# Two transformer blocks: distance attention, rotary softmax attention, routed expert layers

A Trainium2 kernel in raw Bass, and a series of changes to it. Each change is traced through the code, then its result is given.

The kernel runs two blocks over 2048 tokens, each an attention followed by a layer of 64 routed experts, with the residual stream kept in X in SBUF. The PE, Scalar, Pool, Vector and DMA-issuing streams are written separately and are ordered by named semaphores; seven meeting points counted on s_phase, which all five streams pass, divide the work into phases. In samples_a and samples_b the PE works on score units of 1024 columns, and slots such as those of xr, rr and wr are freed by counts such as s_pv and s_bpv. PSUM is one tensor of eight banks that each phase assigns anew. The expert phases loop over 32 pairs of experts in four token steps, with double-buffered weights that Pool splits into high and low parts.

## The inputs

The reference program's inputs, by name, type and shape:

~~~text
L0_attn_a_x: float32 [8, 256, 128]
L0_attn_a_Wq: float32 [128, 128]
L0_attn_a_Wk: float32 [128, 128]
L0_attn_a_Wv: float32 [128, 128]
L0_attn_a_Wo: float32 [128, 128]
L0_attn_b_qkv_w: float32 [384, 128]
L0_attn_b_qkv_b: float32 [384]
L0_attn_b_proj_w: float32 [128, 128]
L0_attn_b_proj_b: float32 [128]
L0_ffn_router_w: float32 [64, 128]
L0_ffn_e_bias: float32 [64]
L0_ffn_Wg: float32 [64, 128, 64]
L0_ffn_Wu: float32 [64, 128, 64]
L0_ffn_Wd: float32 [64, 64, 128]
L0_ffn_SWg: float32 [128, 128]
L0_ffn_SWu: float32 [128, 128]
L0_ffn_SWd: float32 [128, 128]
~~~

## The kernel

This version passes the check below. Parts that the changes do not touch are left out, as marked.

~~~python
from contextlib import ExitStack
import concourse.bass as bass
from concourse import mybir
F32 = mybir.dt.float32
F32R = mybir.dt.float32r
ALU = mybir.AluOpType
ACT = mybir.ActivationFunctionType
AX_X = mybir.AxisListType.X
P = 128
B, N = 8, 256
T = B * N
TILES = T // P
H, HD = 16, 8
E, I = 64, 64
PAIRS = E // 2
GROUPS = 4
GT = T // GROUPS
GTILES = GT // P
LT = 2 * GTILES
UNITS = H // 2
CHUNKS = H // 4
MT = N // P
UC = 2 * MT * N
VW = 32
VH = HD + 1
VB = H * VH + VW - VH + 1
R_MAX = 1e6
R_OVER = float(2 ** 20)
A_MOST = 1e12
BIG = float(2 ** 100)
FF_TOK = 512
FF_STEPS = T // FF_TOK
SCALE_B = HD ** -0.5
AHEAD = UNITS + 3
CR_GRP, CR_SCR = 2, 16
CR_WS, CR_HL, CR_H, CR_YD = 1, 2, 1, FF_STEPS
ROUTE_SCALE = 2.5
C_ID, C_HS, C_ROT, C_COS, C_SIN, C_END = 0, 128, 144, 272, 784, 1296
# ... lines 39 to 41 left out
    def do(self, ins):
        ins.then_inc(self.sem, 1)
        self.n += 1
    def sync(self):
        self.eng.wait_ge(self.sem, self.n)
def hybrid(nc, x, consts, wA, wB, bqk, brow, rwT, wexp, out):
    ctx = ExitStack()
    def sem(name):
        return ctx.enter_context(nc.semaphore(name))
    c_d = nc.dram_tensor("routing_coefficients", [E, T], F32, kind="Internal").ap()
    with ctx:
        def keep(name, shape, dt=F32):
            return ctx.enter_context(nc.sbuf_tensor(name, shape, dt))
        X = keep("X", [P, TILES, P])
# ... lines 56 to 67 left out
        S_QH, S_QL, S_KH, S_KL = range(4)
# ... lines 69 to 73 left out
        ps = ctx.enter_context(nc.psum_tensor("ps", [P, 8 * 512], F32))
        def bank(n, k=1):
            return ps[:, 512 * n:512 * (n + k)]
        with ExitStack() as att:
            def sb(name, shape, dt=F32):
                return att.enter_context(nc.sbuf_tensor(name, shape, dt))
# ... lines 80 to 82 left out
            with ExitStack() as att_a:
                def sa(name, shape, dt=F32):
                    return att_a.enter_context(nc.sbuf_tensor(name, shape, dt))
                gk = sa("gk", [P, CHUNKS, T], F32R)
                gq = sa("gq", [P, T], F32R)
                with ExitStack() as pre:
                    def sp_(name, shape, dt=F32):
                        return pre.enter_context(nc.sbuf_tensor(name, shape, dt))
# ... lines 91 to 101 left out
                    kh = [sp_(f"kh{g}", [P, GT], F32R) for g in range(2)]
                    kl = [sp_(f"kl{g}", [P, GT], F32R) for g in range(2)]
                    tab = [sp_(f"tab{g}", [P, 2 * GTILES * H, 8], F32R) for g in range(2)]
                    tabT = [sp_(f"tabT{k}", [P, GT], F32R) for k in range(2)]
                    an = sp_("an", [P, 2 * GTILES * H])
                    an_abs = sp_("an_abs", [P, 2 * GTILES * H])
                    an_rec = sp_("an_rec", [P, 2 * GTILES * H])
                    an_cls = sp_("an_cls", [P, 2 * GTILES * H, 2])
                    an_hl = sp_("an_hl", [P, 2 * GTILES * H, 2], F32R)
                XR, RR = 4, 4
                xr = sa("xr", [P, XR, 2 * UC])
                rr = sa("rr", [P, RR, 2 * UC])
                osb = sa("osb", [P, CHUNKS, N])
                rden = sa("rden", [P, MT, H])
                otok = sa("otok", [P, MT, P])
                oT = sa("oT", [P, N])
            with ExitStack() as att_b:
                def sb_(name, shape, dt=F32):
                    return att_b.enter_context(nc.sbuf_tensor(name, shape, dt))
# ... lines 121 to 125 left out
                with ExitStack() as pre_b:
                    def pb_(name, shape, dt=F32):
                        return pre_b.enter_context(nc.sbuf_tensor(name, shape, dt))
# ... lines 129 to 152 left out
        with ExitStack() as ffn:
            def sb(name, shape, dt=F32):
                return ffn.enter_context(nc.sbuf_tensor(name, shape, dt))
            xh = sb("xh", [P, T], F32R)
            xl = sb("xl", [P, T], F32R)
            wraw = [sb(f"wraw{s}", [P, 3 * P]) for s in range(2)]
            whi = [sb(f"whi{s}", [P, 3 * P], F32R) for s in range(2)]
            wlo = [sb(f"wlo{s}", [P, 3 * P], F32R) for s in range(2)]
            zr = sb("zr", [P, FF_TOK], F32R)
            one_s = sb("one_s", [P, FF_TOK])
            cT = [sb(f"cT{g}", [E, GT]) for g in range(2)]
            with ExitStack() as rtr:
                def sr(name, shape, dt=F32):
                    return rtr.enter_context(nc.sbuf_tensor(name, shape, dt))
                def two(name, shape, dt=F32):
                    return [sr(f"{name}{g}", shape, dt) for g in range(2)]
                f_xn = two("f_xn", [P, GTILES, P])
                f_xT = two("f_xT", [P, GT])
                sc = sr("sc", [P, LT, E])
                sfc = sr("sfc", [P, LT, E])
# ... lines 173 to 177 left out
                gr = sr("gr", [P, LT, 12])
                gm = sr("gm", [P, LT, 8])
                mk = sr("mk", [P, LT, E])
                k8 = sr("k8", [P, LT, 8])
                mr = sr("mr", [P, LT, E])
                wsel = sr("wsel", [P, LT, E])
                wsum = sr("wsum", [P, LT])
                wrec = sr("wrec", [P, LT])
                coef = sr("coef", [P, LT, E])
            cbc = [sb(f"cbc{s}", [P, T]) for s in range(2)]
            sg = [sb(f"sg{s}", [P, FF_TOK]) for s in range(2)]
            h1 = [sb(f"h1{s}", [P, FF_TOK]) for s in range(2)]
            hf = [sb(f"hf{s}", [P, FF_TOK]) for s in range(2)]
            hh = [sb(f"hh{s}", [P, FF_TOK], F32R) for s in range(4)]
            hl = [sb(f"hl{s}", [P, FF_TOK], F32R) for s in range(4)]
            yT = sb("yT", [P, T])
        s_x = [sem(f"x_group_loaded{g}") for g in range(GROUPS)]
        s_id = sem("identity_loaded")
        s_wa = sem("a_weights_loaded")
        s_in = sem("late_inputs_loaded")
        s_bin = sem("b_inputs_loaded")
        s_out = sem("output_stored")
        s_phase = sem("phase_done")
        s_mark = sem("wait_carrier")
        s_eps = sem("eps_ready")
        s_blk = sem("blocks_ready")
        s_sel = sem("selectors_ready")
        s_wn = sem("natural_weights_ready")
        s_vone = sem("v_ones_ready")
        s_stat = sem("stats_ready")
        s_std = sem("std_ready")
        s_xn = sem("xn_ready")
        s_xnT = sem("xnT_in_psum")
# ... lines 211 to 236 left out
        s_oP = sem("o_token_major_in_psum")
        s_on = sem("o_normalised")
        s_oT = sem("oT_in_psum")
        s_oTs = sem("oT_ready")
        s_wo = sem("projection_in_psum")
        s_ores = sem("attention_added")
        s_pbx = sem("projection_bias_added")
        s_whi = sem("expert_weight_highs_ready")
        s_perm = sem("permutations_ready")
        s_sgn = sem("rotation_signs_ready")
        s_nat = sem("rope_tables_in_psum")
        s_natc = sem("rope_tables_ready")
        s_p1 = sem("q_rope_parts_in_psum")
        s_p2 = sem("k_rope_parts_in_psum")
        s_u = sem("rope_products_ready")
        s_rope = sem("rope_ready")
        s_s1 = sem("b_scores_in_psum")
        s_mx = sem("b_max_read")
        s_ms = sem("b_max_split_ready")
# ... lines 256 to 294 left out
        def meet(eng, n):
            eng.sem_inc(s_phase, 1)
            eng.wait_ge(s_phase, 5 * n)
# ... lines 298 to 372 left out
        def _(pe):
            def mm(o, l, r, start=True, stop=True, **kw):
                return pe.matmul(o, l, r, start=start, stop=stop, **kw)
# ... lines 376 to 446 left out
            def prepare_a():
                project_a(0)
                norms_a(0)
                for g in range(GROUPS):
                    if g + 1 < GROUPS:
                        project_a(g + 1)
                        norms_a(g + 1)
                    select_a(g)
# ... lines 455 to 481 left out
            def pv_a(s, c):
                C = CHUNKS * s + c
# ... lines 484 to 500 left out
            def o_projected(s):
                pe.wait_ge(s_oTs, s + 1)
                for m in range(MT):
                    last = mm(bank(7)[:, m * P:(m + 1) * P], oT[:, m * P:(m + 1) * P], wa[:, 3 * P:4 * P])
                last.then_inc(s_wo, 1)
            def samples_a():
                diff(0)
                recip(0)
                for s in range(B + 2):
                    for u in range(UNITS):
                        U = s * UNITS + u
                        if U + 1 < B * UNITS:
                            diff(U + 1)
                            recip(U + 1)
                        if 1 <= s <= B:
                            if u in (0, 1):
                                pv_a(s - 1, u)
                            elif u in (4, 5):
                                pv_a(s - 1, u - 2)
                        if 2 <= s:
                            if u == 2:
                                o_token_major(s - 2)
                            elif u == 5:
                                o_transposed(s - 2)
                            elif u == 7:
                                o_projected(s - 2)
            def rope_tables():
                pe.wait_ge(s_perm, 1)
                mm(bank(5), perm[:, 0, :], cstb[:, C_COS:C_COS + GT])
                mm(bank(6), perm[:, 0, :], cstb[:, C_SIN:C_SIN + GT])
                for r in range(2):
                    last = mm(bank(7)[:, 2 * r:2 * r + 2], perm[:, r, :], bqk_s[:, :])
                last.then_inc(s_nat, 1)
            def project_b(g):
                G = GROUPS + g
                pe.wait_ge(s_xn, G + 1)
                if g >= 1:
                    pe.wait_ge(s_u, 2 * g)
                for t in range(GTILES):
                    last = pe.transpose(bank(0)[:, t * P:(t + 1) * P], b_xn[g % 2][:, t, :], ident)
                last.then_inc(s_xnT, 1)
                if g >= 1:
                    pe.wait_ge(s_vc, G)
                pe.wait_ge(s_xT, G + 1)
                if g == 0:
                    pe.wait_ge(s_wn, 3)
                mm(bank(1), w2[:, 0, 0, :], b_xT[g % 2][:, :])
                mm(bank(2), w2[:, 0, 1, :], b_xT[g % 2][:, :]).then_inc(s_p1, 1)
                mm(bank(3), w2[:, 1, 0, :], b_xT[g % 2][:, :])
                mm(bank(0), w2[:, 1, 1, :], b_xT[g % 2][:, :]).then_inc(s_p2, 1)
                pe.wait_ge(s_u, 2 * g + 1)
                for t in range(GTILES):
                    last = mm(bank(1)[:, t * P:(t + 1) * P], b_xT[g % 2][:, t * P:(t + 1) * P], wb[:, 2 * P:3 * P])
                last.then_inc(s_v, 1)
            def select_b(g):
# ... lines 556 to 559 left out
                L0, R0 = 4 * GROUPS + 2 * g, 3 * GROUPS + 2 * g
                pe.wait_ge(s_outL, L0)
                select_half(0, q_steps)
                pe.wait_ge(s_outR, R0)
                select_half(1, q_steps)
                pe.wait_ge(s_outL, L0 + 1)
                select_half(0, k_steps)
                pe.wait_ge(s_outR, R0 + 1)
                select_half(1, k_steps)
            def prepare_b():
                rope_tables()
                project_b(0)
                pe.wait_ge(s_natc, 2)
                for g in range(GROUPS):
                    if g + 1 < GROUPS:
                        project_b(g + 1)
                    select_b(g)
# ... lines 577 to 609 left out
            def pv_b(s, c):
                C = CHUNKS * s + c
# ... lines 612 to 615 left out
            def samples_b():
                for U in range(AHEAD):
                    b_scores(U)
                    if U == UNITS - 1:
                        b_max_rows(0)
                for U in range(B * UNITS):
                    b_shifted(U)
                    V = U + AHEAD
                    if V < B * UNITS:
                        b_scores(V)
                        if V % UNITS == UNITS - 1:
                            b_max_rows(V // UNITS)
                    if U % 2 == 1 and U >= 3:
                        pv_b((U - 3) // UNITS, (U - 3) % UNITS // 2)
                pv_b(B - 1, CHUNKS - 1)
# ... lines 631 to 679 left out
            def prepare_f(f):
                if f == 0:
                    pe.wait_ge(s_in, 16 * 4)
                logits(f, 0)
                coefs_transposed(f, 0)
                logits(f, 1)
                coefs_transposed(f, 1)
                pe.wait_ge(s_z, f + 1)
                for c in range(FF_STEPS):
                    if c == 3:
                        pe.wait_ge(s_ch, lap(f, 1, 0) + CR_GRP)
                    mm(bank(c), zr[:, 0:P], zr[:, :], start=True, stop=False, skip_group_check=True)
# ... lines 692 to 755 left out
        def _(act):
            st = Steps(act, s_act)
            def norm_std(stage, g):
                act.wait_ge(s_stat, GROUPS * stage + g + 1)
                act.activation(std[g][:, :], mv[g][:, :, 1], ACT.Sqrt, bias=eps_s[:, 0:1]).then_inc(s_std, 1)
            def project_a(g):
                act.wait_ge(s_xnT, g + 1)
# ... lines 763 to 766 left out
                act.activation(sqq[:, :], bank(1), ACT.Square)
                act.activation(sqk[:, :], bank(2), ACT.Square, scale=-0.5).then_inc(s_sq, 1)
                act.activation(qh[g % 2][:, :], bank(1), ACT.Copy)
                act.activation(kh[g % 2][:, :], bank(2), ACT.Copy).then_inc(s_hi, 1)
                act.wait_ge(s_v, g + 1)
                if g == 0:
                    act.wait_ge(s_vone, 1)
                act.activation(vt[:, g * GTILES:(g + 1) * GTILES, 0:H * VH]
                               .rearrange("p t (h c) -> p t h c", c=VH)[:, :, :, 0:HD],
                               bank(3).rearrange("p (t h d) -> p t h d", t=GTILES, d=HD), ACT.Copy).then_inc(s_vc, 1)
            def select_a(g):
# ... lines 778 to 780 left out
                act.wait_ge(s_selL, 4 * g + 1)
                act.activation(qt[:, 0:2, gtok(g)], left, ACT.Identity, bias=qbias[:, 0:1]).then_inc(s_outL, 1)
                act.wait_ge(s_selL, 4 * g + 2)
                act.activation(kt[:, 0:2, gtok(g)], left, ACT.Identity, bias=kbias[:, 0:1]).then_inc(s_outL, 1)
                act.wait_ge(s_selL, 4 * g + 3)
                act.activation(gk[:, 0:2, gtok(g)], left, ACT.Copy).then_inc(s_outL, 1)
                act.wait_ge(s_selL, 4 * g + 4)
                act.activation(gq[:, gtok(g)], bank(4), ACT.Copy).then_inc(s_outL, 1)
            def prepare_a():
                act.wait_ge(s_eps, 1)
                for g in range(GROUPS):
                    norm_std(0, g)
                project_a(0)
                act.wait_ge(s_blk, 1)
                for g in range(GROUPS):
                    if g + 1 < GROUPS:
                        project_a(g + 1)
                    select_a(g)
            def samples_a():
                for half in range(2 * B):
                    even, odd = 2 * half, 2 * half + 1
                    e, o = rr[:, even % RR, :], rr[:, odd % RR, :]
                    act.wait_ge(s_X, 2 * (even + 1))
                    if even >= RR:
                        act.wait_ge(s_pv, even - RR + 1)
                    act.activation(e, xr[:, even % XR, :], ACT.Sqrt, bias=one_c[:, 0:1])
                    act.activation(xr[:, even % XR, :], xr[:, even % XR, :], ACT.Sqrt).then_inc(s_R, 1)
                    act.wait_ge(s_P, half + 1)
                    act.activation(o, o, ACT.Sqrt).then_inc(s_R, 1)
                    act.preload_act_table_set("natural_log_exp_and_others")
                    act.wait_ge(s_S, even + 1)
                    st.do(act.activation(e, e, ACT.Ln))
                    act.wait_ge(s_S, odd + 1)
                    st.do(act.activation(o, o, ACT.Ln, scale=2.0, bias=one_c[:, 0:1]))
                    act.wait_ge(s_act, st.n - 1)
                    act.activation(e, e, ACT.Exp, scale=-2.0).then_inc(s_W, 1)
                    st.sync()
                    act.activation(o, o, ACT.Exp, scale=-1.0).then_inc(s_W, 1)
            def rope_tables():
                act.wait_ge(s_nat, 1)
                act.wait_ge(s_sgn, 1)
                act.activation(cos_s[:, :], bank(5), ACT.Copy)
                act.activation(sin_s[:, :], bank(6), ACT.Copy, scale=sgn[:, 0:1]).then_inc(s_natc, 1)
            def project_b(g):
                G = GROUPS + g
                act.wait_ge(s_xnT, G + 1)
                act.activation(b_xT[g % 2][:, :], bank(0), ACT.Copy).then_inc(s_xT, 1)
            def highs_b(g):
                for k, hi in enumerate((b_qh, b_kh)):
                    act.wait_ge(s_rope, 2 * g + k + 1)
                    last = act.activation(hi[g % 2][:, :], rope[k][:, :], ACT.Copy)
                last.then_inc(s_hi, 1)
            def select_b(g):
                left = bank(4, 2).rearrange("p (c n) -> p c n", c=2)
                act.wait_ge(s_selL, 4 * GROUPS + 2 * g + 1)
                act.activation(qt[:, 0:2, gtok(g)], left, ACT.Copy).then_inc(s_outL, 1)
                act.wait_ge(s_selL, 4 * GROUPS + 2 * g + 2)
                act.activation(kt[:, 0:2, gtok(g)], left, ACT.Identity, bias=kbias[:, 0:1]).then_inc(s_outL, 1)
            def prepare_b():
                for g in range(GROUPS):
                    norm_std(1, g)
                project_b(0)
                rope_tables()
                for g in range(GROUPS):
                    if g + 1 < GROUPS:
                        project_b(g + 1)
                    highs_b(g)
                    select_b(g)
            def samples_b():
                def copy_out(s):
                    act.wait_ge(s_bpv, CHUNKS * (s + 1))
                    act.activation(o_all[:, :, tok(s)], bank(6, 2).rearrange("p (c n) -> p c n", c=CHUNKS), ACT.Copy
                                   ).then_inc(s_bev, 1)
                for U in range(B * UNITS):
                    C = U // 2
                    act.wait_ge(s_s2, U + 1)
                    if C >= CHUNKS:
                        act.wait_ge(s_bpv, C - CHUNKS + 1)
                    act.activation(wr[:, C % CHUNKS, U % 2 * UC:(U % 2 + 1) * UC], bank(2 + 2 * (U % 2), 2), ACT.Exp,
                                   scale=SCALE_B).then_inc(s_e, 1)
                    if U >= UNITS and U % UNITS == 2:
                        copy_out(U // UNITS - 1)
                copy_out(B - 1)
            def o_of_b():
                for c in range(CHUNKS):
                    act.wait_ge(s_oT, B + c + 1)
                    act.activation(b_oT[c % 2][:, :], bank(4 * (c % 2) + 2), ACT.Copy).then_inc(s_oTs, 1)
# ... lines 868 to 881 left out
            def coef_copies(f, i):
                for g in range(2):
                    act.wait_ge(s_cT, lap(f, i, g))
                    act.wait_ge(s_cst[g], 16 * (2 * f + i) + CR_SCR)
                    act.activation(cT[g][:, :], bank(4 * g + 3)[0:E, :], ACT.Copy).then_inc(s_ch, 1)
            def prepare_f(f):
                f_norm_std(f, 0)
                f_norm_copy(f, 0)
                f_norm_std(f, 1)
                scores(f, 0)
                coef_copies(f, 0)
                f_norm_copy(f, 1)
                scores(f, 1)
                coef_copies(f, 1)
            def experts(f):
                s0 = (PAIRS + 1) * FF_STEPS * f
                def silu(n, c, sg_used):
                    act.wait_ge(s_g, n + 1)
                    if sg_used is not None:
                        act.wait_ge(s_h1, sg_used)
                    act.activation(sg[c % 2][:, :], bank(4 + 2 * (c % 2)), ACT.Silu).then_inc(s_sg, 1)
                def high(n, c):
                    act.wait_ge(s_h, n + CR_H)
                    act.wait_ge(s_yd, n - FF_STEPS + CR_YD)
                    act.activation(hh[c][:, :], hf[c % 2][:, :], ACT.Copy).then_inc(s_hh, 1)
                for c in range(FF_STEPS):
                    silu(s0 + c, c, s0 + c - 1 if s0 + c >= 2 else None)
                    if c >= 1:
                        high(s0 + c, c - 1)
                with act.Fori(0, PAIRS // 2) as i:
                    for s in range(2):
                        for c in range(FF_STEPS):
                            n = i * (2 * FF_STEPS) + (s0 + (s + 1) * FF_STEPS + c)
                            silu(n, c, n - 1)
                            high(n, (c - 1) % FF_STEPS)
                end = s0 + (PAIRS + 1) * FF_STEPS
                high(end, FF_STEPS - 1)
                for c in range(FF_STEPS):
                    act.wait_ge(s_yd, end - (FF_STEPS - 1 - c) + CR_YD)
                    act.activation(yT[:, c * FF_TOK:(c + 1) * FF_TOK], bank(c), ACT.Copy).then_inc(s_yT, 1)
                act.wait_ge(s_yT, FF_STEPS * (f + 1))
            act.sem_inc(s_ch, CR_GRP)
            prepare_a()
            act.wait_ge(s_outL, 4 * GROUPS)
            meet(act, 1)
            samples_a()
            act.wait_ge(s_W, CHUNKS * B)
            meet(act, 2)
            prepare_f(0)
            act.wait_ge(s_ch, GROUPS + CR_GRP)
            meet(act, 3)
            experts(0)
            meet(act, 4)
            prepare_b()
            act.wait_ge(s_outL, 6 * GROUPS)
            meet(act, 5)
            samples_b()
            o_of_b()
            act.wait_ge(s_oTs, B + CHUNKS)
            meet(act, 6)
            prepare_f(1)
            act.wait_ge(s_ch, 2 * GROUPS + CR_GRP)
            meet(act, 7)
            experts(1)
        @block.gpsimd
        def _(pool):
            def natural(w):
                return w.rearrange("p (u g d) -> p g d u", g=2, d=HD)
            def stacked(w):
                return w.rearrange("p (g d u) -> p g d u", g=2, d=HD)
            def selectors():
# ... lines 953 to 971 left out
                pool.tensor_scalar(to_k[:, :, :, 6:7], of_k[:, :, :, 5:6], R_OVER, None, ALU.mult)
                pool.tensor_scalar(to_k[:, :, :, 7:8], of_k[:, :, :, 4:5], R_OVER, None, ALU.mult).then_inc(s_sel, 1)
                pool.wait_ge(s_blk, 1)
                twice = blk[:, :, :].unsqueeze(2).broadcast_to([P, 4, 2, HD])
# ... lines 976 to 980 left out
                pool.tensor_copy(nsel[:, 0, :, 24:26], blk[:, :, 6:8])
                pool.tensor_copy(nsel[:, 1, :, 26:28], blk[:, :, 6:8]).then_inc(s_sel, 1)
            def prepare_a():
                pool.memset(one_c[:, :], 1.0)
                pool.wait_ge(s_wa, 16)
                pool.tensor_copy(natural(wn[:, 0:P]), stacked(wa[:, 0:P])).then_inc(s_wn, 1)
                pool.tensor_scalar(natural(wn[:, P:2 * P]), stacked(wa[:, P:2 * P]), -2.0, None, ALU.mult
                                   ).then_inc(s_wn, 1)
                selectors()
                pool.memset(vt[:, :, :], 1.0).then_inc(s_vone, 1)
            def samples_a():
                for C in range(CHUNKS * B):
                    pool.wait_ge(s_R, C + 1)
                    pool.tensor_tensor(rr[:, C % RR, :], xr[:, C % XR, :], rr[:, C % RR, :], ALU.add).then_inc(s_S, 1)
            def prepare_b():
                def other_half(w, e):
                    return w.rearrange("p k (h e i) -> p k h e i", e=2, i=HD // 2)[:, :, :, e, :]
                pool.wait_ge(s_bin, 16 * 4)
                pool.tensor_copy(natural(perm[:, 0, :]), stacked(ident)).then_inc(s_pool, 1)
                for k in range(2):
                    last = pool.tensor_copy(natural(w2[:, k, 0, :]), stacked(wb[:, k * P:(k + 1) * P]))
                last.then_inc(s_pool, 1)
                pool.wait_ge(s_pool, 2)
                for e in range(2):
                    last = pool.tensor_copy(other_half(perm[:, 1:2, :], e), other_half(perm[:, 0:1, :], 1 - e))
                last.then_inc(s_perm, 1)
                pool.wait_ge(s_pool, 3)
                for e in range(2):
                    last = pool.tensor_copy(other_half(w2[:, :, 1, :], e), other_half(w2[:, :, 0, :], 1 - e))
                last.then_inc(s_wn, 1)
                pool.memset(vt[:, :, :], 1.0).then_inc(s_vone, 1)
                pool.memset(mtok[:, :, :].rearrange("p t n -> p (t n)").bitcast(F32), 0.0)
                pool.memset(mxs[:, :, :].rearrange("p c n -> p (c n)").bitcast(F32), 0.0).then_inc(s_pool, 1)
                for g in range(GROUPS):
                    for k in range(2):
                        pool.wait_ge(s_u, 2 * g + k + 1)
                        if g >= 1:
                            pool.wait_ge(s_hi, GROUPS + g)
                            pool.wait_ge(s_lo, GROUPS + g)
                        pool.tensor_tensor(rope[k][:, :], u1[k][:, :], u2[k][:, :], ALU.add).then_inc(s_rope, 1)
                pool.wait_ge(s_pool, 4)
                to_m = mxs[:, :, :].rearrange("p c (j r) -> p c j r", r=32)[:, :, :, 24:26]
                of_m = ident.rearrange("p (j x) -> p j x", x=32)[:, :, 0:8].rearrange("p j (c e) -> p c j e", e=2)
                pool.tensor_copy(to_m, of_m).then_inc(s_sel, 1)
            def samples_b():
                xb = X[:, :, :]
                pool.tensor_tensor(xb, xb, pb_s[:, :].unsqueeze(1).broadcast_to([P, TILES, P]), ALU.add
                                   ).then_inc(s_pbx, 1)
            def split(slot, n, loaded):
                pool.wait_ge(s_wl[slot], loaded)
                pool.sem_inc(s_mark, 1)
                pool.tensor_copy(whi[slot][:, :], wraw[slot][:, :]).then_inc(s_whi, 1)
                pool.wait_ge(s_whi, n)
                pool.tensor_tensor(wlo[slot][:, :], wraw[slot][:, :], whi[slot][:, :],
                                   ALU.subtract).then_inc(s_ws, 1)
            def experts(f):
                w0 = (PAIRS + 1) * f
                s0 = (PAIRS + 1) * FF_STEPS * f
                loads = ((PAIRS // 2) * f, (PAIRS // 2 + 1) * f + 1)
                with pool.Fori(0, PAIRS // 2) as i:
                    for s in range(2):
                        pool.wait_ge(s_yd, i * (2 * FF_STEPS) + (s0 + s * FF_STEPS + CR_YD))
                        split(s, i * 2 + (w0 + 2 + s), i * 16 + 16 * (loads[s] + 1))
                pool.wait_ge(s_ws, w0 + PAIRS + 1 + CR_WS)
            def prepare_experts(f):
                pool.memset(zr[:, :].bitcast(F32), 0.0)
                pool.memset(one_s[:, :], 1.0).then_inc(s_z, 1)
                split(1, (PAIRS + 1) * f + 1, 16 * ((PAIRS // 2 + 1) * f + 1))
            pool.sem_inc(s_ws, CR_WS)
            prepare_a()
            pool.wait_ge(s_vone, 1)
            pool.wait_ge(s_sel, 2)
            meet(pool, 1)
            samples_a()
            pool.wait_ge(s_S, CHUNKS * B)
            meet(pool, 2)
            prepare_experts(0)
            pool.wait_ge(s_ws, 1 + CR_WS)
            meet(pool, 3)
            experts(0)
            meet(pool, 4)
            prepare_b()
            pool.wait_ge(s_vone, 2)
            pool.wait_ge(s_sel, 3)
            meet(pool, 5)
            samples_b()
            pool.wait_ge(s_pbx, 1)
            meet(pool, 6)
            prepare_experts(1)
            pool.wait_ge(s_ws, PAIRS + 2 + CR_WS)
            meet(pool, 7)
            experts(1)
        @block.vector
        def _(dve):
            st = Steps(dve, s_dve)
            def norm_stats(stage, g, done):
# ... lines 1077 to 1085 left out
            def norm_apply(g, to, done):
                for j in range(GTILES):
                    last = dve.tensor_scalar(to[:, j, :], X[:, g * GTILES + j, :], mv[g][:, j, 0:1],
                                             rstd[g][:, j:j + 1], ALU.subtract, ALU.mult)
                last.then_inc(done, 1)
            def blocks():
# ... lines 1092 to 1097 left out
                dve.tensor_tensor(kbias[:, :], an[:, 0:1], an[:, 1:2], ALU.add)
                dve.tensor_tensor(qbias[:, :], an[:, 2:3], an[:, 3:4], ALU.add).then_inc(s_blk, 1)
            def lows_a(g):
                dve.wait_ge(s_hi, g + 1)
# ... lines 1102 to 1140 left out
            def prepare_a():
                dve.wait_ge(s_x[0], 16)
                norm_stats(0, 0, s_stat)
                norm_scale(0, 0)
                st.sync()
                norm_apply(0, xn[0], s_xn)
                blocks()
                for g in range(1, GROUPS):
                    dve.wait_ge(s_x[g], 16)
                    norm_stats(0, g, s_stat)
                for g in range(1, GROUPS):
                    norm_scale(0, g)
                st.sync()
                norm_apply(1, xn[1], s_xn)
                lows_a(0)
                tables_a(0)
                for g in range(GROUPS):
                    if g + 2 < GROUPS:
                        dve.wait_ge(s_xnT, g + 1)
                        norm_apply(g + 2, xn[g % 2], s_xn)
                    select_a(g)
                    if g + 1 < GROUPS:
                        lows_a(g + 1)
                        tables_a(g + 1)
            def samples_a():
                def clamp(U):
                    C = U // 2
# ... lines 1168 to 1172 left out
                def ratio(U):
                    C = U // 2
                    at = slice(U % 2 * UC, (U % 2 + 1) * UC)
                    dve.wait_ge(s_G, U + 1)
                    dve.wait_ge(s_N, U + 1)
                    dve.scalar_tensor_tensor(xr[:, C % XR, at], bank(2, 2), R_MAX, xr[:, C % XR, at],
                                             ALU.min, ALU.mult).then_inc(s_X, 1)
                def product(C):
                    dve.wait_ge(s_X, 2 * C + 2)
                    if C >= RR:
                        dve.wait_ge(s_pv, C - RR + 1)
                    dve.scalar_tensor_tensor(rr[:, C % RR, :], xr[:, C % XR, :], 1.0, xr[:, C % XR, :],
                                             ALU.add, ALU.mult).then_inc(s_P, 1)
                def copy_out(s):
                    dve.wait_ge(s_pv, CHUNKS * (s + 1))
                    if s >= 1:
                        dve.wait_ge(s_oP, s)
                    dve.tensor_copy(osb[:, :, :], bank(4, 2).rearrange("p (c n) -> p c n", c=CHUNKS)).then_inc(s_ev, 1)
# ... lines 1191 to 1200 left out
                def transposed(s):
                    dve.wait_ge(s_oT, s + 1)
                    if s >= 1:
                        dve.wait_ge(s_wo, s)
                    dve.tensor_copy(oT[:, :], bank(6)[:, 0:N]).then_inc(s_oTs, 1)
                def residual(s):
                    dve.wait_ge(s_wo, s + 1)
                    xg = X[:, MT * s:MT * (s + 1), :]
                    dve.tensor_tensor(xg, xg, bank(7)[:, 0:N].rearrange("p (m d) -> p m d", d=P), ALU.add
                                      ).then_inc(s_ores, 1)
                for s in range(B + 2):
                    for u in range(UNITS):
                        U = s * UNITS + u
                        if s < B:
                            clamp(U)
                        if u == 0 and s >= 3:
                            residual(s - 3)
                        if u == 3 and s >= 2:
                            normalise(s - 2)
                        if u == 6 and s >= 2:
                            transposed(s - 2)
                        if u == 7 and 1 <= s <= B:
                            copy_out(s - 1)
                        if s < B:
                            ratio(U)
                            if u % 4 == 3:
                                product(U // 2)
                residual(B - 1)
            def prepare_b():
                def rope_parts(g):
                    for k in range(2):
                        dve.wait_ge((s_p1, s_p2)[k], g + 1)
# ... lines 1233 to 1236 left out
                        dve.scalar_tensor_tensor(u2[k][:, :], bank((2, 0)[k]), b2[:, 1, k:k + 1], sin_s[:, :],
                                                 ALU.add, ALU.mult).then_inc(s_u, 1)
                def v_biased(g):
                    dve.wait_ge(s_v, GROUPS + g + 1)
                    if g == 0:
                        dve.wait_ge(s_vone, 2)
                    dve.tensor_tensor(vt[:, g * GTILES:(g + 1) * GTILES, 0:H * VH]
                                      .rearrange("p t (h c) -> p t h c", c=VH)[:, :, :, 0:HD],
                                      bank(1).rearrange("p (t h d) -> p t h d", t=GTILES, d=HD),
                                      bv_s[:, :].rearrange("p (h d) -> p h d", d=HD).unsqueeze(1)
                                      .broadcast_to([P, GTILES, H, HD]), ALU.add).then_inc(s_vc, 1)
                def lows_b(g):
                    dve.wait_ge(s_hi, GROUPS + g + 1)
# ... lines 1250 to 1252 left out
                def select_b(g):
                    right = bank(6, 2).rearrange("p (c n) -> p c n", c=2)
                    dve.wait_ge(s_selR, 3 * GROUPS + 2 * g + 1)
                    dve.tensor_copy(qt[:, 2:4, gtok(g)], right).then_inc(s_outR, 1)
                    dve.wait_ge(s_selR, 3 * GROUPS + 2 * g + 2)
                    dve.tensor_scalar(kt[:, 2:4, gtok(g)], right, kbias[:, 0:1], None, ALU.add).then_inc(s_outR, 1)
                for g in range(GROUPS):
                    norm_stats(1, g, s_stat)
                for g in range(GROUPS):
                    norm_scale(1, g)
                first = ident.rearrange("p (h d) -> p h d", d=HD)[:, :, 0:HD // 2]
                by_head = mx[:, :, :, :].rearrange("p c j t -> p (c j t)")[:, 0:H]
                st.do(dve.tensor_reduce(by_head, first, AX_X, ALU.add))
                st.sync()
                norm_apply(0, b_xn[0], s_xn)
                norm_apply(1, b_xn[1], s_xn)
                st.do(dve.tensor_reduce(sgn[:, :], by_head, AX_X, ALU.add))
                st.sync()
                dve.tensor_scalar(sgn[:, :], sgn[:, :], -2.0, 1.0, ALU.mult, ALU.add).then_inc(s_sgn, 1)
                dve.wait_ge(s_nat, 1)
                st.do(dve.tensor_copy(b2[:, :, :], bank(7)[:, 0:4].rearrange("p (r k) -> p r k", k=2)))
                st.sync()
                dve.sem_inc(s_natc, 1)
                dve.wait_ge(s_bin, 16 * 4)
                dve.wait_ge(s_natc, 2)
                rope_parts(0)
                v_biased(0)
                for g in range(GROUPS):
# ... lines 1281 to 1288 left out
            def samples_b():
# ... lines 1290 to 1294 left out
                def max_rows(s):
# ... lines 1296 to 1312 left out
                    dve.tensor_tensor(q2[s % 2][:, :, :], bank(0, 2).rearrange("p (c n) -> p c n", c=CHUNKS),
                                      qt[:, :, tok(s)], ALU.add).then_inc(s_q2, 1)
                dve.wait_ge(s_sel, 3)
                for U in range(B * UNITS):
                    head_max(U)
                    if U % UNITS == UNITS - 1:
                        max_rows(U // UNITS)
            def o_of_b():
                def normalise(c, half):
                    n = 2 * c + half
                    dve.wait_ge(s_oP, B + n + 1)
                    raw = bank(4 * (c % 2), 2).rearrange("p (r j x) -> p r j x", r=8, x=32)
                    den = b_rden[c % 2][:, 8 * half:8 * half + 8, :]
                    st.do(dve.reciprocal(den, raw[:, :, :, HD]))
                    st.sync()
                    if c >= 2:
                        dve.wait_ge(s_oT, B + c - 1)
                    dve.tensor_tensor(b_otok[c % 2][:, :, :].rearrange("p j (r d) -> p r j d", d=HD)
                                      [:, 8 * half:8 * half + 8, :, :], raw[:, :, :, 0:HD],
                                      den.unsqueeze(3).broadcast_to([P, 8, 4, HD]), ALU.mult).then_inc(s_on, 1)
                def residual(c):
                    dve.wait_ge(s_wo, B + c + 1)
                    xg = X[:, 4 * c:4 * (c + 1), :]
                    dve.tensor_tensor(xg, xg, bank(4 * (c % 2) + 3).rearrange("p (t d) -> p t d", d=P), ALU.add
                                      ).then_inc(s_ores, 1)
                dve.wait_ge(s_pbx, 1)
                for c in range(CHUNKS):
                    normalise(c, 0)
                    if c >= 1:
                        residual(c - 1)
                    normalise(c, 1)
                residual(CHUNKS - 1)
# ... lines 1345 to 1406 left out
            def prepare_f(f):
                marks()
                if f == 0:
                    dve.wait_ge(s_ores, B)
                else:
                    dve.wait_ge(s_ores, B + CHUNKS)
                f_norm(f, 0)
                f_norm_apply(f, 0)
                lows(f, 0)
                f_norm(f, 1)
                route(f, 0)
                f_norm_apply(f, 1)
                lows(f, 1)
                route(f, 1)
            def experts(f):
# ... lines 1422 to 1431 left out
                def weigh(n, c, coefs):
                    dve.wait_ge(s_h1, n + 1)
                    dve.wait_ge(s_hl, n - 1 + CR_HL)
                    dve.tensor_tensor(hf[c % 2][:, :], h1[c % 2][:, :], coefs, ALU.mult).then_inc(s_h, 1)
                dve.wait_ge(s_z, f + 1)
                for c in range(FF_STEPS):
# ... lines 1438 to 1452 left out
                for c in range(FF_STEPS):
                    dve.wait_ge(s_yP, FF_STEPS * f + c + 1)
                    xg = X[:, c * GTILES:(c + 1) * GTILES, :]
                    dve.tensor_tensor(xg, xg, bank(4 + c).rearrange("p (t d) -> p t d", d=P),
                                      ALU.add).then_inc(s_res, 1)
                dve.wait_ge(s_res, FF_STEPS * (f + 1))
            dve.sem_inc(s_hl, CR_HL)
            dve.sem_inc(s_h, CR_H)
            dve.memset(eps_s[:, :], 1e-5).then_inc(s_eps, 1)
            prepare_a()
            dve.wait_ge(s_outR, 3 * GROUPS)
            meet(dve, 1)
            samples_a()
            dve.wait_ge(s_ores, B)
            meet(dve, 2)
            prepare_f(0)
            meet(dve, 3)
            experts(0)
            meet(dve, 4)
            prepare_b()
            dve.wait_ge(s_outR, 5 * GROUPS)
            meet(dve, 5)
            samples_b()
            o_of_b()
            dve.wait_ge(s_ores, B + CHUNKS)
            meet(dve, 6)
            prepare_f(1)
            meet(dve, 7)
            experts(1)
_OUTS = [((8, 256, 128), "float32")]
def _feature_order():
    import numpy as np
    g, d, u = (a.ravel() for a in np.meshgrid(np.arange(2), np.arange(HD), np.arange(UNITS), indexing="ij"))
    head = 2 * u + g
# ... lines 1487 to 1523 left out
def kernel(**inputs):
# ... lines 1525 to 1530 left out
    for name, a in _layout(inputs).items():
        a = _np.ascontiguousarray(a)
        arrays[f"in_{name}_dram"] = a
        args.append(nc.dram_tensor(f"in_{name}_dram", a.shape, _mybir.dt.from_np(a.dtype), kind="ExternalInput").ap())
    for i, (shape, dtype) in enumerate(_OUTS):
        dt = _mybir.dt.from_np(_np.dtype(dtype))
        args.append(nc.dram_tensor(f"out_{i}_dram", shape, dt, kind="ExternalOutput").ap())
# ... lines 1538 to 1541 left out
~~~

## The check

Each version is built for the chip and then run in the instruction-level simulator with its race detector on. The run must end, and the outputs must be finite and agree with the reference within bounds. A version can fail by a data race (a PSUM bank conflict among them), a semaphore race, a deadlock, NaN or inf, wrong values, a read of memory that it has not written, or a refusal by the build. The simulator fills memory that was never written with NaN and refuses most reads of bytes that still belong to an earlier tile.

## Change 1, to the kernel above

~~~diff
--- before.py
+++ after.py
@@ -1215,7 +1215,9 @@
                             clamp(U)
                         if u == 0 and s >= 3:
                             residual(s - 3)
-                        if u == 3 and s >= 2:
+                        if u == 1 and s >= 2:
+                            copy_out(s - 2)
+                        if u == 4 and s >= 2:
                             normalise(s - 2)
                         if u == 6 and s >= 2:
                             transposed(s - 2)
~~~

In samples_a the Vector engine now also calls copy_out(s - 2) at u == 1, keeping the call at u == 7, and runs normalise at u == 4 instead of u == 3. Two things are to be checked: whether bank(4, 2) still holds sample s - 2, with no pv_a write under way, whenever copy_out reads it, and whether the s_ev counts still match the samples its waiters expect.

`copy_out(s)` waits `dve.wait_ge(s_pv, CHUNKS * (s + 1))`, for s of 1 or more also waits on s_oP, then reads banks 4 and 5 and raises s_ev. Sample 0 is copied at s = 1, u = 7, which puts s_ev at 1. At s = 2, u = 1 the Vector engine calls `copy_out(0)` again: s_pv >= 4 is already met, and s_oP is skipped. On the PE, `pv_a(1, 0)` comes at s = 2, u = 0 and starts sample 1 in bank 4. It can ask for no more than s_ev 1, since in the kernel above 2 comes only from `copy_out(1)`, which itself needs s_pv >= 8. So the first copy releases the PE, and the second read of bank 4 is unordered with its write. The Trainium skill's page "PSUM — Partial Sum Buffer" calls such a pair a collision that the hardware does not arbitrate.

The counts slip as well: s_ev stands at 2 after sample 0's second copy, with sample 1 uncopied. Waiters for 2 come later than `pv_a(1, 0)`, so the bank is met first.

Verdict: it fails with a data race.

Result: the version failed with a data race.

~~~text
PsumBankConflict: PSUM bank conflict (core 0): PE WRITE(ps) and the earlier DVE READ(ps) both use PSUM bank 4, partitions 0-31, and nothing orders them: the earlier instruction is DVE instruction #167 and engine PE is only synchronized with DVE instructions through #165. Two engines may not access one 2048-byte PSUM bank within the same 32-partition quadrant at the same time, reads included and whether or not their bytes overlap (here partitions 0-127 on DVE and 0-31 on PE): the bank is one single-ported RAM per partition and the hardware does not arbitrate. On trn2 the NEFF runs to completion and NRT reports TRAINIUM_NC_ERROR_TYPE_PSUM_COLLISION (NRT_EXEC_COMPLETED_WITH_ERR, code 1004), a colliding read can return corrupted data and a colliding Activation or DVE write is mostly dropped; measured for every pairing of a PE write, an Activation read or write and a DVE read or write in one block, clean across quadrants and across banks. Order the two with a semaphore wait, or put them on different banks. (neuron-cc's scheduler fences such pairs, in a pass concourse does not run; Tile serializes the accesses to each PSUM bank.)
[cut]
~~~

## Change 2, to the kernel above

~~~diff
--- before.py
+++ after.py
@@ -198,7 +198,6 @@
         s_bin = sem("b_inputs_loaded")
         s_out = sem("output_stored")
         s_phase = sem("phase_done")
-        s_mark = sem("wait_carrier")
         s_eps = sem("eps_ready")
         s_blk = sem("blocks_ready")
         s_sel = sem("selectors_ready")
@@ -937,7 +936,6 @@
             meet(act, 5)
             samples_b()
             o_of_b()
-            act.wait_ge(s_oTs, B + CHUNKS)
             meet(act, 6)
             prepare_f(1)
             act.wait_ge(s_ch, 2 * GROUPS + CR_GRP)
@@ -1028,7 +1026,6 @@
                                    ).then_inc(s_pbx, 1)
             def split(slot, n, loaded):
                 pool.wait_ge(s_wl[slot], loaded)
-                pool.sem_inc(s_mark, 1)
                 pool.tensor_copy(whi[slot][:, :], wraw[slot][:, :]).then_inc(s_whi, 1)
                 pool.wait_ge(s_whi, n)
                 pool.tensor_tensor(wlo[slot][:, :], wraw[slot][:, :], whi[slot][:, :],
@@ -1048,11 +1045,8 @@
                 split(1, (PAIRS + 1) * f + 1, 16 * ((PAIRS // 2 + 1) * f + 1))
             pool.sem_inc(s_ws, CR_WS)
             prepare_a()
-            pool.wait_ge(s_vone, 1)
-            pool.wait_ge(s_sel, 2)
             meet(pool, 1)
             samples_a()
-            pool.wait_ge(s_S, CHUNKS * B)
             meet(pool, 2)
             prepare_experts(0)
             pool.wait_ge(s_ws, 1 + CR_WS)
@@ -1060,11 +1054,8 @@
             experts(0)
             meet(pool, 4)
             prepare_b()
-            pool.wait_ge(s_vone, 2)
-            pool.wait_ge(s_sel, 3)
             meet(pool, 5)
             samples_b()
-            pool.wait_ge(s_pbx, 1)
             meet(pool, 6)
             prepare_experts(1)
             pool.wait_ge(s_ws, PAIRS + 2 + CR_WS)
~~~

The change drops s_mark and its increment in split, the Scalar engine's s_oTs wait before meet 6, and six Pool waits before meets 1, 2, 5 and 6. Two things are to be checked: whether the last writes counted by s_oTs, s_vone, s_sel, s_S and s_pbx are awaited before dependent use, and whether split's tensor_copy still follows the s_wl[slot] wait.

`meet` raises s_phase with a bare `sem_inc`. By the Trainium skill's page "PSUM — Partial Sum Buffer" such an increment does not wait for running instructions, while the Scalar, Vector and GpSimd queues are strict FIFO. In Pool's `prepare_a` the selectors precede the `vt` memset, so s_vone covers both; the Scalar engine waits `act.wait_ge(s_vone, 1)` before writing `vt`, then s_outL >= 16 before meet 1. Its last Ln waits for s_S >= 32, and s_W >= 32 precedes meet 2. The Vector engine takes s_vone >= 2 in `v_biased(0)`, ahead of s_outR >= 20 at meet 5; it takes s_sel >= 3 in `samples_b` and s_pbx >= 1 in `o_of_b`. The last `b_oT` copy feeds the projection that raises s_wo to 12; `residual(3)` waits for that, and s_ores >= 12 precedes meet 6. Each last write is awaited by its user or by a stream that raises s_phase after it.

In `split` the wait on `s_wl[slot]` still stands ahead of `tensor_copy` in Pool's stream. No printed line waits for s_mark, so its increment held nothing.

Verdict: it passes the check.

Result: the version passed the check.

## Change 3, on top of change 2

~~~diff
--- before.py
+++ after.py
@@ -242,7 +242,6 @@
         s_pbx = sem("projection_bias_added")
         s_whi = sem("expert_weight_highs_ready")
         s_perm = sem("permutations_ready")
-        s_sgn = sem("rotation_signs_ready")
         s_nat = sem("rope_tables_in_psum")
         s_natc = sem("rope_tables_ready")
         s_p1 = sem("q_rope_parts_in_psum")
@@ -541,8 +540,6 @@
                 if g >= 1:
                     pe.wait_ge(s_vc, G)
                 pe.wait_ge(s_xT, G + 1)
-                if g == 0:
-                    pe.wait_ge(s_wn, 3)
                 mm(bank(1), w2[:, 0, 0, :], b_xT[g % 2][:, :])
                 mm(bank(2), w2[:, 0, 1, :], b_xT[g % 2][:, :]).then_inc(s_p1, 1)
                 mm(bank(3), w2[:, 1, 0, :], b_xT[g % 2][:, :])
@@ -817,7 +814,7 @@
                     act.activation(o, o, ACT.Exp, scale=-1.0).then_inc(s_W, 1)
             def rope_tables():
                 act.wait_ge(s_nat, 1)
-                act.wait_ge(s_sgn, 1)
+                act.wait_ge(s_perm, 2)
                 act.activation(cos_s[:, :], bank(5), ACT.Copy)
                 act.activation(sin_s[:, :], bank(6), ACT.Copy, scale=sgn[:, 0:1]).then_inc(s_natc, 1)
             def project_b(g):
@@ -921,10 +918,8 @@
                 act.wait_ge(s_yT, FF_STEPS * (f + 1))
             act.sem_inc(s_ch, CR_GRP)
             prepare_a()
-            act.wait_ge(s_outL, 4 * GROUPS)
             meet(act, 1)
             samples_a()
-            act.wait_ge(s_W, CHUNKS * B)
             meet(act, 2)
             prepare_f(0)
             act.wait_ge(s_ch, GROUPS + CR_GRP)
@@ -932,7 +927,6 @@
             experts(0)
             meet(act, 4)
             prepare_b()
-            act.wait_ge(s_outL, 6 * GROUPS)
             meet(act, 5)
             samples_b()
             o_of_b()
@@ -1259,7 +1253,7 @@
                 norm_apply(1, b_xn[1], s_xn)
                 st.do(dve.tensor_reduce(sgn[:, :], by_head, AX_X, ALU.add))
                 st.sync()
-                dve.tensor_scalar(sgn[:, :], sgn[:, :], -2.0, 1.0, ALU.mult, ALU.add).then_inc(s_sgn, 1)
+                dve.tensor_scalar(sgn[:, :], sgn[:, :], -2.0, 1.0, ALU.mult, ALU.add).then_inc(s_perm, 1)
                 dve.wait_ge(s_nat, 1)
                 st.do(dve.tensor_copy(b2[:, :, :], bank(7)[:, 0:4].rearrange("p (r k) -> p r k", k=2)))
                 st.sync()
@@ -1451,21 +1445,17 @@
             dve.sem_inc(s_h, CR_H)
             dve.memset(eps_s[:, :], 1e-5).then_inc(s_eps, 1)
             prepare_a()
-            dve.wait_ge(s_outR, 3 * GROUPS)
             meet(dve, 1)
             samples_a()
-            dve.wait_ge(s_ores, B)
             meet(dve, 2)
             prepare_f(0)
             meet(dve, 3)
             experts(0)
             meet(dve, 4)
             prepare_b()
-            dve.wait_ge(s_outR, 5 * GROUPS)
             meet(dve, 5)
             samples_b()
             o_of_b()
-            dve.wait_ge(s_ores, B + CHUNKS)
             meet(dve, 6)
             prepare_f(1)
             meet(dve, 7)
~~~

On the earlier version, s_perm takes over the signal of s_sgn, and the s_wn wait in project_b and several Scalar and Vector waits before meets are removed. Two things are to be checked: whether all of w2 is written before project_b(0) reads it, and whether s_perm at 1 guarantees the PE in rope_tables that Pool has written perm.

Pool writes w2[:, k, 0, :], then perm[:, 1, :] with its increment of s_perm, and last w2[:, :, 1, :], which takes s_wn to 3. Without `pe.wait_ge(s_wn, 3)`, `project_b(0)` still waits on s_xn, raised by the Vector engine, and s_xT, raised by the Scalar engine. Neither counts Pool's last copies, so the read of w2[:, 0, 1, :] is unordered with them. In the PE's `prepare_b`, though, `rope_tables()` stands ahead of `project_b(0)`.

There the PE waits `pe.wait_ge(s_perm, 1)` and reads perm. Two instructions now add 1 to s_perm: Pool's copy and the Vector engine's `tensor_scalar` on sgn. The latter follows norms of X and reductions that start from ident; the line tying the Vector engine to the PE's tables, `dve.wait_ge(s_nat, 1)`, comes after it. Either increment can meet the PE's wait, and if it is the Vector engine's, perm may be unwritten. The Scalar engine's s_perm >= 2 needs both and is safe. The dropped s_outL >= 24, guarding a read of banks 4 and 5, matters only from meet 5 on.

Verdict: it fails with a semaphore race.

Result: the version failed with a semaphore race.

~~~text
SemaphoreRace: DVE (I-5707) increments semaphore 153:permutations_ready from 1 to 2 and is not ordered after PE (I-1877)'s wait for it >= 1, which can be met by Pool (I-4502) (incremented it to 1) and also by this update: on hardware the wait may pass after either.
~~~
